# A change to a kernel

A Trainium2 kernel in raw Bass. Each change is traced through the code before it is run; then its result is given, and at the end why.

## The inputs

From the reference program:

~~~python
kernel_name = 'mk_adaln_d1_jaxref_r4_376f7b'
~~~

The reference program's inputs, by name, type and shape:

~~~text
L0_attn_x: float32 [1, 2048, 512]
L0_attn_Q_w: float32 [16, 512, 128]
L0_attn_Q_b: float32 [16, 128]
L0_attn_K_w: float32 [16, 512, 128]
L0_attn_K_b: float32 [16, 128]
L0_attn_V_w: float32 [16, 512, 128]
L0_attn_V_b: float32 [16, 128]
L0_attn_O_w: float32 [16, 128, 512]
L0_attn_O_b: float32 [512]
L0_ffn_Wr: float32 [512, 64]
L0_ffn_router_bias: float32 [64]
L0_ffn_Wg: float32 [64, 512, 128]
L0_ffn_Wu: float32 [64, 512, 128]
L0_ffn_Wd: float32 [64, 128, 512]
L0_ffn_Sg: float32 [2, 512, 512]
L0_ffn_Su: float32 [2, 512, 512]
L0_ffn_Sd: float32 [2, 512, 512]
L0_c: float32 [1, 512]
L0_wmod: float32 [512, 3072]
~~~

## The kernel

This version passes the check below. Parts that the changes do not touch are left out, as marked.

~~~python
from contextlib import ExitStack
import numpy as np
import concourse.bass as bass
from concourse import mybir
F32 = mybir.dt.float32
F32R = mybir.dt.float32r
BF16 = mybir.dt.bfloat16
I32 = mybir.dt.int32
U32 = mybir.dt.uint32
ALU = mybir.AluOpType
ACT = mybir.ActivationFunctionType
AX_X = mybir.AxisListType.X
# ... lines 13 to 21 left out
def adaln_block(nc, x, Q_w, Q_b, K_w, K_b, V_w, V_b, O_w, O_b, Wr, router_bias, Wg, Wu, Wd, Sg, Su, Sd,
                c_in, wmod, out):
    _, S, D = x.shape
    H, _, DH = Q_w.shape
    E, _, HE = Wg.shape
    NS, _, HS = Sg.shape
    TOPK = 4
    CAP = 128
    NT = S // P
    DC = D // P
    QB = S // 512
    TB = 4
# ... lines 34 to 38 left out
    assert DH == P and HE == P and D == 512 and CAP == P
    n2_dram = nc.dram_tensor("n2_dram", [S, D], F32, kind="Internal").ap()
    table_dram = nc.dram_tensor("table_dram", [TRASH + S * TOPK, 1], I32, kind="Internal").ap()
    yb_dram = nc.dram_tensor("yb_dram", [E * CAP, D], F32, kind="Internal").ap()
    with ExitStack() as ctx:
# ... lines 44 to 47 left out
        STRIPS, GENS, PTS = 5, 2, 3
        AHEAD = PTS - 1
        strip = [bank(f"strip{i}") for i in range(STRIPS)]
        gen = [bank(f"gen{i}") for i in range(GENS)]
# ... lines 52 to 54 left out
        acc = keep.place("acc", [P, NT, D], F32)
# ... lines 56 to 61 left out
        ga_bc = keep.place("ga_bc", [P, D], F32)
        gb_bc = keep.place("gb_bc", [P, D], F32)
# ... lines 64 to 106 left out
        n1 = pre.place("n1", [P, 2, TB, D], F32)
        h_tmp = pre.place("h_tmp", [P, DC, 512], F32)
        wmod_sb = pre.place("wmod_sb", [P, DC, 3 * D], F32)
        sc_bc = pre.place("sc_bc", [P, DC, P], F32)
        mod_tmp = pre.place("mod_tmp", [P, 2, D], F32)
        bias_rows = pre.place("bias_rows", [3 * H, P], F32)
        assert pre.at <= scored - D * 4, pre.at
        gob = SbufMap(nc, scored - D * 4).place("gob", [P, D], F32)
# ... lines 115 to 117 left out
        n2 = f.place("n2", [P, 2, TB, D], F32)
# ... lines 119 to 121 left out
        io = SbufMap(nc, f.at - 2 * TB * D * 4)
        xb = io.place("xb", [P, EX, D], F32)
        yb = io.place("yb", [P, EX, D], F32)
# ... lines 125 to 129 left out
        s_hi[1] = f.place("s_hi1", [P, 3, D], F32R)
        s_lo[1] = f.place("s_lo1", [P, 3, D], F32R)
# ... lines 132 to 154 left out
        wd_sb = f.place("wd_sb", [P, EX, D], F32)
        xbT = f.place("xbT", [P, 2, D], F32)
# ... lines 157 to 160 left out
        s_raw = late.place("s_raw", [P, 3, D], F32)
        s_hi[0] = late.place("s_hi0", [P, 3, D], F32R)
        s_lo[0] = late.place("s_lo0", [P, 3, D], F32R)
# ... lines 164 to 181 left out
        for at in (routed_experts_at, early_end - 2 * TB * D * 4):
            g_ = SbufMap(nc, at)
            gath += [g_.place(f"gath{len(gath) + i}", [P, TOPK, D], F32) for i in range(2)]
        c_landed = sem("c_landed")
        mod_landed = [sem(f"mod_landed_{n}") for n in ("sa_ca", "ga", "sb_cb", "gb")]
# ... lines 187 to 211 left out
        n2_stored = [sem(f"n2_stored{i}") for i in range(2)]
        zero_stored = sem("zero_stored")
        logitsT_mm, logitsT_out = sem("logitsT_mm"), sem("logitsT_out")
        logits_mm, r_shift, r_exp, picked_ready, pos_mm, routed = (
            sem("logits_mm"), sem("r_shift"), sem("r_exp"), sem("picked_ready"), sem("pos_mm"), sem("routed"))
# ... lines 217 to 219 left out
        down_done, down_out = sem("down_done"), sem("down_out")
# ... lines 221 to 223 left out
        xb_turned, xbT_ready = sem("xb_turned"), sem("xbT_ready")
# ... lines 225 to 234 left out
            order += [("o", (j - 1) % QB, t) for t in range(TB)]
        NG = len(order)
        G = {u: n for n, u in enumerate(order)}
        HI = {u: n for n, u in enumerate([u for u in order if u[0] in "qkt"])}
        NHI = len(HI)
        G_PRE, HI_PRE = NG - G["q", 0, 0], NHI - HI["q", 0, 0]
        def nth(kind, j, t, h):
            return h * NG + (G_PRE + G[kind, j, t] + 1)
        def nth_hi(kind, j, h):
            return h * NHI + (HI_PRE + HI[kind, j, 0] + 1)
        def bank_of(kind, j, t):
            return gen[G[kind, j, t] % GENS]
        OUTS_END = NG * H + G_PRE
        LN2_STATS = {(1, 7): 0, (3, 13): 2}
        LN2_ROWS = {(2, 5): 0}
        LN2_CHUNKS = {(j, 8 + ch): (j - 2, ch) for j in (2, 3) for ch in range(DC)}
        CHUNK_SCALED, CHUNK_HI, CHUNK_LO = (3, 6), (3, 12), (3, 14)
        def ln2_bank(b, ch):
            return gen[ch % GENS] if b < 2 else strip[ch % 2]
        def ln2_tmp(b, ch):
            return h2_tmp[0 if b == 0 else ch % 2]
        def units(j):
            return TB * (j + 1)
        def strips_before(j):
            return sum(2 * units(i) for i in range(j))
        def turned_before(j):
            return sum(units(i) for i in range(j))
        NSTRIP, NTURN = strips_before(QB), turned_before(QB)
        assert NG % GENS == 0 and NSTRIP % STRIPS == 0
        def score_units(j):
# ... lines 265 to 278 stand in the diff
        assert EU % EX == 0 and EU >= 2 * TB
        ROUTING = {2: [("scores", 0), ("best", 0)], 3: [("scores", 1), ("experts", 0)], 4: [("pick", 0), ("best", 1)],
                   5: [("place", 0)], 6: [("rows", 0), ("experts", 1)], 7: [("pick", 1)], 8: [("place", 1)],
                   9: [("rows", 1)]}
        block = ctx.enter_context(nc.Block())
        @block.sync
        def _(sp):
            sp.dma_start(c_col[:], c_in.rearrange("o (c p) -> p (o c)", p=P),
                         allow_slow_non_contiguous=True).then_inc(c_landed, 16)
            wm = wmod.rearrange("(c p) n -> p c n", p=P)
            xt = x.rearrange("o (t p) d -> p (o t) d", p=P)
            w_dram = [w.rearrange("h (c p) d -> h p c d", p=P) for w in (Q_w, K_w, V_w)]
            w_dram.append(O_w.rearrange("h p (c d) -> h p c d", d=P))
            def load_x(b):
# ... lines 293 to 305 stand in the diff
            sp.dma_start(wmod_sb[:, :, 0:2 * D], wm[:, :, 3 * D:5 * D]).then_inc(mod_landed[2], 16)
            sp.wait_ge(mod_mm, 4)
            sp.dma_start(wmod_sb[:, :, 2 * D:3 * D], wm[:, :, 5 * D:6 * D]).then_inc(mod_landed[3], 16)
            sp.wait_ge(w_split, 3)
            sp.dma_start(raw[3][:], w_dram[3][0]).then_inc(raw_landed[3], 16)
            with sp.Fori(0, H - 1) as h:
                for n in range(4):
                    sp.wait_ge(w_split, h * 4 + (1, 2, 4, 7)[n])
                    sp.dma_start(raw[n][:], w_dram[n][bass.ds(h + 1, 1)].rearrange("o p c d -> (o p) c d")
                                 ).then_inc(raw_landed[n], 16)
            n2v = n2_dram.rearrange("(b t p) d -> b p t d", p=P, t=TB)
            def store_n2(b):
                sp.wait_ge(ln_norm, NT + TB * b + TB)
                sp.dma_start(n2v[b], n2[:, b % 2]).then_inc(n2_stored[b % 2], 16)
            store_n2(0)
            def load_chunk(c):
                if c >= 1:
                    sp.wait_ge(sw_split, c)
                s, cols = c // (SC // NS), slice(c % (SC // NS) * P, c % (SC // NS) * P + P)
                for part, w in ((GATE, Sg), (UP, Su)):
                    sp.dma_start(s_raw[:, part, :].rearrange("p (c h) -> p c h", c=DC),
                                 w[s].rearrange("(c p) h -> p c h", p=P)[:, :, cols]).then_inc(sw_landed, 16)
                sp.dma_start(s_raw[:, DOWN, :], Sd[s][cols, :]).then_inc(sw_landed, 16)
            sp.wait_ge(strip_done, NSTRIP * (H - 1) + strips_before(QB - 1) + units(QB - 1))
            load_chunk(0)
            store_n2(1)
            store_n2(2)
            sp.wait_ge(gen_out, GENS + OUTS_END + TB)
            sp.dma_start(wr_sb[:], Wr.rearrange("(c p) e -> p c e", p=P)).then_inc(wr_landed, 16)
            sp.dma_start(rb_bc[:], router_bias.partition_broadcast(P)).then_inc(rb_landed, 16)
# ... lines 336 to 340 left out
            for c in range(2, MOE_CHUNKS[0]):
# ... lines 342 to 351 left out
            for c in MOE_CHUNKS:
# ... lines 353 to 356 left out
            load_chunk(MOE_CHUNKS[-1] + 1)
# ... lines 358 to 369 left out
            for c in range(MOE_CHUNKS[-1] + 2, SC):
# ... lines 371 to 373 left out
            with sp.Fori(0, NT) as t:
                sp.wait_ge(down_out, t + (NT * (SC - 1) + 1))
# ... lines 376 to 379 left out
        def _(pool):
# ... lines 381 to 383 left out
                ins.then_inc(pool_step, 1)
                pool.wait_ge(pool_step, steps[0])
            def wait_alone(semaphore, value):
                pool.wait_ge(semaphore, value)
                pool.sem_inc(pool_waited, 1)
            link(nc.gpsimd.memset(ident[:], 0.0))
            nc.gpsimd.affine_select(out=ident[:], in_=ident[:], compare_op=ALU.not_equal, fill=1.0, base=0,
                                    pattern=[[-1, P]], channel_multiplier=1).then_inc(consts, 1)
            link(nc.gpsimd.memset(ident_bf[:], 0.0))
            nc.gpsimd.affine_select(out=ident_bf[:], in_=ident_bf[:], compare_op=ALU.not_equal, fill=1.0, base=0,
                                    pattern=[[-1, P]], channel_multiplier=1).then_inc(consts, 1)
            link(nc.gpsimd.memset(mask_bf[:], 0.0))
            nc.gpsimd.affine_select(out=mask_bf[:], in_=mask_bf[:], compare_op=ALU.is_ge, fill=MASKED, base=0,
                                    pattern=[[-1, P]], channel_multiplier=1).then_inc(consts, 1)
            nc.gpsimd.memset(neghalf[:], -0.5).then_inc(consts, 1)
            def ln_scales(base, b):
                pool.wait_ge(ln_stats, base + TB * b + TB)
                tiles = slice(TB * b, TB * b + TB)
                link(nc.gpsimd.tensor_scalar(veps[:, tiles], meanvar[:, tiles, 1], EPS, None, ALU.add))
                nc.gpsimd.tensor_tensor(rstd[:, tiles], veps[:, tiles], neghalf[:, tiles], ALU.pow
                                        ).then_inc(ln_rstd, 1)
            pool.wait_ge(consts, 4)
            def ln_lo(b):
                for ch in range(DC):
                    pool.wait_ge(ln_mod, DC * b + ch + 1)
                    cols = slice(512 * b, 512 * b + 512)
                    nc.gpsimd.tensor_tensor(hT_lo[:, ch, cols], h_tmp[:, ch, :], hT_hi[:, ch, cols].bitcast(F32),
                                            ALU.subtract).then_inc(ln_split, 1)
            ln_scales(0, 0)
            pool.wait_ge(mod_out, 1)
# ... lines 414 to 423 stand in the diff
                pool.wait_ge(w_hi, h * 4 + (n + 1))
                nc.gpsimd.tensor_tensor(w_lo_t[n][:], raw[n][:], w_hi_t[n][:].bitcast(F32), ALU.subtract
                                        ).then_inc(w_split, 1)
            def take_bias(h):
                src = biasT[:].rearrange("p (n h) -> p n h", n=3)[:, :, bass.ds(h, 1)].rearrange("p n o -> p (n o)")
                nc.gpsimd.tensor_copy(bias_now[:], src).then_inc(bias_ready, 1)
            def scale_wo(h):
                pool.wait_ge(raw_landed[3], h * 16 + 16)
                nc.gpsimd.tensor_tensor(raw[3][:].rearrange("p c d -> p (c d)"), raw[3][:].rearrange("p c d -> p (c d)"),
                                        ga_bc[:], ALU.mult).then_inc(wo_scaled, 1)
            pool.wait_ge(gob_ready, 1)
            pool.wait_ge(ln_norm, NT)
            for t in list(range(NT - TB, NT)) + list(range(NT - TB)):
                nc.gpsimd.tensor_tensor(acc[:, t, :], acc[:, t, :], gob[:], ALU.add).then_inc(resid, 1)
            with pool.Fori(0, H - 1) as h:
                scale_wo(h)
                split_lo(3, h)
                split_lo(0, h + 1)
                split_lo(1, h + 1)
                split_lo(2, h + 1)
                take_bias(h + 1)
            scale_wo(H - 1)
            split_lo(3, H - 1)
            for b in range(QB):
                ln_scales(NT, b)
            pool.wait_ge(gen_out, GENS + OUTS_END + TB)
            nc.gpsimd.memset(zeros_i[:], 0).then_inc(consts, 1)
            link(nc.gpsimd.memset(tri_bf[:], 0.0))
            nc.gpsimd.affine_select(out=tri_bf[:], in_=tri_bf[:], compare_op=ALU.is_ge, fill=1.0, base=0,
# ... lines 453 to 468 left out
            pool.wait_ge(n2_stored[0], 32)
            pool.wait_ge(n2_stored[1], 32)
# ... lines 471 to 492 left out
        def _(act):
            act.wait_ge(c_landed, 16)
            nc.scalar.activation(c_exp[:], c_col[:], ACT.Exp, scale=-1.0).then_inc(c_act, 1)
            def ln_modulate(b):
                for ch in range(DC):
# ... lines 498 to 500 left out
                    nc.scalar.activation(hT_hi[:, ch, 512 * b:512 * b + 512], strip[ch][:], ACT.Identity,
                                         bias=modT[:, ch:ch + 1], scale=scale_a[:, ch:ch + 1])
                    nc.scalar.activation(h_tmp[:, ch, :], strip[ch][:], ACT.Identity,
# ... lines 504 to 531 left out
            def turned_hi(j, h, last):
                for kk in range(units(j)):
# ... lines 534 to 538 left out
                    nc.scalar.activation(pT_hi[:, kk % PTS, c0:512], strip[u % STRIPS][:, c0:512], ACT.Copy
# ... lines 540 to 594 left out
            def router_beside(step):
                if step == 0:
# ... lines 597 to 600 left out
                if step == 1:
                    for ch in range(DC):
                        ln2_mod(3, ch)
                if step in (1, 2):
                    for b in (2 * step - 2, 2 * step - 1):
# ... lines 606 to 608 left out
                if step in (2, 3):
                    tiles = slice(NT // 2 * (step - 2), NT // 2 * (step - 1))
                    act.wait_ge(r_shift, step - 1)
                    nc.scalar.activation(scores[:, tiles], prod[:, tiles], ACT.Exp).then_inc(r_exp, 1)
            def shared_units(pairs, gate_up, beside):
                for step, (c, b) in enumerate(pairs):
                    n = c * QB + b
                    shared_silu(n, n % 2, gate_up[n % len(gate_up)][0])
                    if b == 1 and c + 1 < SC:
                        split_chunk_hi(c + 1)
                    shared_hi(n, n % 2)
                    beside(step)
            shared_units(BEFORE, GATE_UP, router_beside)
# ... lines 622 to 632 left out
            for m, c in enumerate(MOE_CHUNKS):
                split_chunk_hi(c + 1)
                with act.Fori(0, QB) as b:
                    first = b * EU + m * QB * EU
                    n = b + c * QB
                    expert_T(first, 0)
                    shared_silu(n, 0, GATE_UP[0][0])
                    for i in range(EU):
                        if i + 1 < EU:
                            expert_T(first + (i + 1), i + 1)
                        expert_silu(first + i, i)
                        if i == 1:
                            shared_hi(n, 0)
            shared_units(AFTER, GATE_UP_AFTER, lambda step: None)
        @block.vector
        def _(dve):
# ... lines 649 to 673 left out
            def ln_normalise(base, b, dst):
                dve.wait_ge(ln_rstd, base // TB + b + 1)
                dve.wait_ge(ln_stats, base + TB * b + TB)
                if b >= 2:
                    dve.wait_ge(ln_turned, base + DC * (b - 2) + DC)
                for t in range(TB):
                    i = TB * b + t
                    nc.vector.tensor_scalar(dst[:, b % 2, t, :], acc[:, i, :], meanvar[:, i, 0:1], rstd[:, i:i + 1],
                                            ALU.subtract, ALU.mult).then_inc(ln_norm, 1)
            def columns(first, src):
# ... lines 684 to 686 left out
                link(nc.vector.tensor_reduce(modT[:, first:first + DC], tmp, AX_X, ALU.add))
            def scale_of(first, dst):
                nc.vector.tensor_scalar(dst[:], modT[:, first:first + DC], 1.0, None, ALU.add).then_inc(mod_out, 1)
# ... lines 690 to 694 left out
            def gen_out_of(kind, j, t, h):
                src = bank_of(kind, j, t)
                if kind in "qkt":
                    dve.wait_ge(gen_hi, nth_hi(kind, j, h))
                else:
                    dve.wait_ge(gen_done, nth(kind, j, t, h))
                if kind == "q":
                    ins = nc.vector.scalar_tensor_tensor(qT_lo[:], src[:], bias_now[:, 0:1], qT_hi[:].bitcast(F32),
                                                         ALU.add, ALU.subtract)
                elif kind == "k":
                    cols = slice(512 * j, 512 * j + 512)
                    ins = nc.vector.scalar_tensor_tensor(kT_lo[:, cols], src[:], bias_now[:, 1:2],
                                                         kT_hi[:, cols].bitcast(F32), ALU.add, ALU.subtract)
                elif kind == "v":
                    ins = nc.vector.tensor_scalar(vT_f[:], src[:], bias_now[:, 2:3], None, ALU.add)
                elif kind == "t":
                    rows = slice(TB * j, TB * j + TB)
                    ins = nc.vector.tensor_tensor(v_lo[:, rows, :], src[:].rearrange("p (t d) -> p t d", t=TB),
                                                  v_hi[:, rows, :].bitcast(F32), ALU.subtract)
                else:
                    i = TB * j + t
                    if t == 0:
                        dve.wait_ge(rinv_ready, h * QB + (1 if j == QB - 1 else j + 2))
                        dve.wait_ge(resid, TB if j == QB - 1 else NT)
                    ins = nc.vector.scalar_tensor_tensor(acc[:, i, :], src[:], rinv[:, i:i + 1], acc[:, i, :],
                                                         ALU.mult, ALU.add)
                ins.then_inc(gen_out, 1)
            def scores_out(j, h):
                for n, (t, ch, w) in enumerate(score_units(j)):
# ... lines 724 to 726 left out
                    nc.vector.tensor_scalar(probs[:, at:at + w], strip[u % STRIPS][:, 0:w], SCALE, None, ALU.mult,
# ... lines 728 to 732 left out
            def ln2_rows(b):
                if b >= 2:
                    dve.wait_ge(n2_stored[b % 2], 16)
                ln_normalise(NT, b, n2)
# ... lines 737 to 748 left out
            def turned_lo(j, h, last):
                for kk in range(units(j)):
# ... lines 751 to 753 left out
                    nc.vector.tensor_tensor(pT_lo[:, kk % PTS, c0:512], strip[u % STRIPS][:, c0:512],
                                            pT_hi[:, kk % PTS, c0:512].bitcast(F32), ALU.subtract
                                            ).then_inc(strip_out, 1)
                    if 0 <= kk - AHEAD < TB:
                        gen_out_of("o", (j - 1) % QB, kk - AHEAD, h)
# ... lines 759 to 766 left out
                    if last and (j, kk) == CHUNK_SCALED:
                        scale_chunk(0)
                    if last and (j, kk) == CHUNK_LO:
                        split_chunk_lo(0)
                for t in range(units(j) - AHEAD, TB):
                    gen_out_of("o", (j - 1) % QB, t, h)
                dve.wait_ge(attn_hi, h * QB + (j + 1))
                nc.vector.tensor_tensor(at_lo[:], pv[:], at_hi[:].bitcast(F32), ALU.subtract).then_inc(attn_split, 1)
                nc.vector.reciprocal(rinv[:, TB * j:TB * j + TB], rsum[:, TB * j:TB * j + TB]).then_inc(rinv_ready, 1)
            def head(h, last):
                for j in range(QB):
                    gen_out_of("t", j, 0, h)
                    scores_out(j, h)
                    if j < QB - 1 or not last:
                        for kind in "qkv":
                            gen_out_of(kind, (j + 1) % QB, 0, h)
                    else:
                        dve.wait_ge(gen_out, nth("t", j, 0, h) + GENS)
                        dve.sem_inc(gen_done, 3)
                        dve.sem_inc(gen_out, 3)
                        ln_stat(NT, 1)
                        ln2_rows(1)
                    turned_lo(j, h, last)
            def split_lo(n):
                dve.wait_ge(w_hi, n + 1)
                nc.vector.tensor_tensor(w_lo_t[n][:], raw[n][:], w_hi_t[n][:].bitcast(F32), ALU.subtract
                                        ).then_inc(w_split, 1)
            def ln_stat_of(b):
                dve.wait_ge(x_landed[b], 16)
                ln_stat(0, b)
# ... lines 797 to 804 stand in the diff
            columns(DC, gen[1])
# ... lines 806 to 822 stand in the diff
            dve.wait_ge(mod_mm, 6)
            columns(4 * DC, strip[4])
            scale_of(4 * DC, scale_b)
            gen_out_of("k", 0, 0, -1)
            dve.wait_ge(ob_landed, 16)
            nc.vector.tensor_tensor(gob[:], ga_bc[:], gob[:], ALU.mult).then_inc(gob_ready, 1)
            dve.wait_ge(mod_mm, 7)
            gate(pv[:], gb_bc)
            gen_out_of("v", 0, 0, -1)
            dve.wait_ge(mod_out, 5)
            dve.wait_ge(gob_ready, 1)
            dve.wait_ge(ln_split, NT)
            dve.wait_ge(c_step, 5)
            dve.wait_ge(rinv_ready, 1)
            dve.sem_inc(strip_out, STRIPS)
            dve.sem_inc(attn_split, 1)
            dve.wait_ge(gen_out, nth("v", 0, 0, -1) + GENS)
            dve.sem_inc(gen_done, TB)
            dve.sem_inc(gen_out, TB)
            with dve.Fori(0, H - 1) as h:
                head(h, False)
            head(H - 1, True)
            dve.wait_ge(rinv_ready, QB * H + 1)
            for t in range(TB):
                dve.wait_ge(gen_done, OUTS_END + t + 1)
                i = NT - TB + t
                nc.vector.scalar_tensor_tensor(acc[:, i, :], gen[t % GENS][:], rinv[:, i:i + 1], acc[:, i, :],
                                               ALU.mult, ALU.add).then_inc(gen_out, 1)
            dve.wait_ge(gen_out, GENS + OUTS_END + TB)
            ln2_rows(2)
            ln_stat(NT, QB - 1)
            def shared_mult(n, buf, up):
                dve.wait_ge(up_done, n + 1)
                dve.wait_ge(silu_done, n + 1)
                nc.vector.tensor_tensor(sil_s[:, buf, :], up[:], sil_s[:, buf, :], ALU.mult).then_inc(hs_whole, 1)
            def shared_lo(n, buf):
                dve.wait_ge(hs_hi_ready, n + 1)
                nc.vector.tensor_tensor(hs_lo[:, buf, :], sil_s[:, buf, :], hs_hi[:, buf, :].bitcast(F32),
                                        ALU.subtract).then_inc(hs_split, 1)
            def shared_out(n, tile, t, downs):
                dve.wait_ge(down_done, n * TB + (t + 1))
                row = acc[:, tile:tile + 1, :] if isinstance(tile, int) else acc[:, bass.ds(tile, 1), :]
                row = row.rearrange("p o d -> p (o d)")
                nc.vector.tensor_tensor(row, downs[t % len(downs)][:], row, ALU.add).then_inc(down_out, 1)
            def shared_units(pairs, gate_up, downs, beside):
                for step, (c, b) in enumerate(pairs + [(None, None)]):
# ... lines 869 to 875 stand in the diff
                        n = c * QB + b
                        shared_mult(n, n % 2, gate_up[n % len(gate_up)][1])
                    if step >= 1:
                        for args in shared_outs[2:4]:
                            shared_out(*args)
                    if c is not None:
                        shared_lo(n, n % 2)
                        if b == 0 and c + 1 < SC:
                            scale_chunk(c + 1)
                        if b == 1 and c + 1 < SC:
                            split_chunk_lo(c + 1)
                    beside(step)
            half = NT // 2
            mx, total, inv, inv4 = r_stat
            t0, t1, t2 = r_tmp
            def tiles_of(s):
                return slice(half * s, half * s + half)
            def wide(t, s):
                return t[:, tiles_of(s)].unsqueeze(2).to_broadcast([P, half, E])
            def in_bank(s):
                return strip[s][:].rearrange("p (t e) -> p t e", e=E)
            def route_scores(s):
                m = tiles_of(s)
                dve.wait_ge(rb_landed, 16)
                dve.wait_ge(logits_mm, 2 * s + 2)
                link(nc.vector.tensor_tensor(scores[:, m], in_bank(s), rb_bc[:].unsqueeze(1).to_broadcast([P, half, E]),
                                             ALU.add))
                link(nc.vector.tensor_reduce(mx[:, m], scores[:, m], AX_X, ALU.max))
                nc.vector.tensor_tensor(prod[:, m], scores[:, m], wide(mx, s), ALU.subtract).then_inc(r_shift, 1)
            def route_best(s):
# ... lines 906 to 936 left out
            def route_place(s):
                m = tiles_of(s)
                dve.wait_ge(pos_mm, s + 1)
                link(nc.vector.tensor_copy(pos[:, m], in_bank(s)))
                for k in range(TOPK):
                    link(nc.vector.tensor_tensor(prod[:, m], onehot[k][:, m], pos[:, m], ALU.mult))
                    link(nc.vector.tensor_reduce(pos_k[:, m, k], prod[:, m], AX_X, ALU.add))
            def route_rows(s):
                m = tiles_of(s)
                link(nc.vector.tensor_scalar(valid[:, m], pos_k[:, m], float(CAP), None, ALU.is_lt))
                link(nc.vector.tensor_tensor(w_top[:, m], w_top[:, m], valid[:, m], ALU.mult))
                link(nc.vector.tensor_scalar(t0[:, m], pos_k[:, m], float(CAP - 1), None, ALU.min))
                link(nc.vector.scalar_tensor_tensor(t1[:, m], idx_f[:, m], float(CAP), t0[:, m], ALU.mult, ALU.add))
                link(nc.vector.tensor_copy(slot_u[:, m], t1[:, m]))
                link(nc.vector.scalar_tensor_tensor(t0[:, m], pos_k[:, m], float(E), idx_f[:, m], ALU.mult, ALU.add))
                link(nc.vector.tensor_copy(t1[:, m], trash_i[:, m]))
                link(nc.vector.tensor_tensor(t0[:, m], t0[:, m], t1[:, m], ALU.subtract))
                link(nc.vector.tensor_tensor(t2[:, m], t0[:, m], valid[:, m], ALU.mult))
                link(nc.vector.tensor_tensor(t0[:, m], t2[:, m], t1[:, m], ALU.add))
                nc.vector.tensor_copy(scat_u[:, m], t0[:, m]).then_inc(routed, 1)
            def ffn_beside(step):
                if step == 0:
                    dve.wait_ge(wr_hi_ready, 1)
                    nc.vector.tensor_tensor(wr_lo[:], wr_sb[:], wr_hi[:].bitcast(F32), ALU.subtract
                                            ).then_inc(wr_split, 1)
                    for ch in range(DC):
                        ln2_lo(2, ch)
                    ln2_rows(3)
                if step == 1:
                    for ch in range(DC):
                        ln2_lo(3, ch)
# ... lines 968 to 981 stand in the diff
                                        ).then_inc(e_h, 1)
            def expert_out(e, i, uses):
                dve.wait_ge(e_down, e + 1)
                dve.wait_ge(yb_stored[i % EX], uses * 16 + 16)
                nc.vector.tensor_tensor(yb[:, i % EX, :], e_out[:], gb_bc[:], ALU.mult).then_inc(yb_ready, 1)
            for m, c in enumerate(MOE_CHUNKS):
                scale_chunk(c + 1)
                split_chunk_lo(c + 1)
                with dve.Fori(0, QB) as b:
                    first = b * EU + m * QB * EU
                    use = b * (EU // EX) + m * QB * (EU // EX)
                    n = b + c * QB
                    for i in range(EU):
                        expert_mult(first + i, i)
                        if i == 0:
                            shared_mult(n, 0, GATE_UP[0][1])
                        if i == 2:
                            shared_lo(n, 0)
                        if i >= 1:
                            expert_out(first + (i - 1), i - 1, use + (i - 1) // EX)
                        if i >= EU - TB + 1:
                            t = i - (EU - TB + 1)
                            shared_out(n, b * TB + t, t, DOWNS)
                    shared_out(n, b * TB + (TB - 1), TB - 1, DOWNS)
                    expert_out(first + (EU - 1), EU - 1, use + (EU - 1) // EX)
            def combine_beside(step):
                if step not in COMBINE:
                    return
                pair = (2 * COMBINE[step], 2 * COMBINE[step] + 1)
                dve.wait_ge(down_out, TB * (UNIT_AFTER + step))
                for k in range(TOPK):
                    for t in pair:
# ... lines 1014 to 1024 left out
            shared_units(AFTER, GATE_UP_AFTER, DOWNS_AFTER, combine_beside)
        @block.tensor
        def _(pe):
# ... lines 1028 to 1031 left out
            def mod_rows(o, part):
                for ch in range(DC):
                    last = nc.tensor.matmul(o[:], sc_bc[:, ch, :], wmod_sb[:, ch, part * D:part * D + D],
                                            start=ch == 0, stop=ch == DC - 1)
                last.then_inc(mod_mm, 1)
            def ln_turn(b):
                for ch in range(DC):
                    if b >= 1:
                        pe.wait_ge(ln_mod, DC * (b - 1) + ch + 1)
                    for t in range(TB):
                        if ch == 0:
                            pe.wait_ge(ln_norm, TB * b + t + 1)
                        last = nc.tensor.transpose(strip[ch][:, P * t:P * t + P], n1[:, b % 2, t, P * ch:P * ch + P],
# ... lines 1045 to 1077 left out
            def score(j, h):
                pe.wait_ge(gen_out, nth("k", j, 0, h - 1 if j == 0 else h) + GENS)
                for n, (t, ch, w) in enumerate(score_units(j)):
                    u = strips_before(j) + n
                    pe.wait_ge(strip_out, h * NSTRIP + (u + 1))
                    o = strip[u % STRIPS]
# ... lines 1084 to 1090 left out
            def turn_and_sum(j, h, last):
                n = units(j)
                pe.wait_ge(row_probs, h * NT + TB * (j + 1))
                def turn(kk):
                    u = strips_before(j) + n + kk
                    pe.wait_ge(strip_out, h * NSTRIP + (u + 1))
                    for t in range(first_col(j, kk) // P, TB):
                        at = row_at[t] + P * kk
                        last = nc.tensor.transpose(strip[u % STRIPS][:, P * t:P * t + P], probs[:, at:at + P], ident[:])
# ... lines 1100 to 1130 left out
            def head(h, last):
                for j in range(QB):
# ... lines 1133 to 1136 left out
                    if j < QB - 1 or not last:
                        for n, kind in enumerate("qkv"):
# ... lines 1139 to 1144 left out
            pe.wait_ge(mod_landed[0], 16)
            mod_rows(gen[0], 0)
            mod_rows(gen[1], 1)
            ln_turn(0)
            pe.wait_ge(mod_landed[1], 16)
            mod_rows(strip[4], 2)
            ln_turn(1)
            pe.wait_ge(mod_landed[2], 16)
# ... lines 1153 to 1157 left out
            mod_rows(strip[4], 1)
            project(1, "k", 0, -1)
            ln_turn(3)
            pe.wait_ge(mod_landed[3], 16)
# ... lines 1162 to 1170 left out
            for t in range(TB):
                pe.wait_ge(gen_out, OUTS_END + t + 1)
                out_project(t, gen[t % GENS])
# ... lines 1174 to 1185 left out
            def turn_logits(b):
# ... lines 1187 to 1189 left out
                for t in range(TB):
                    at = E * (TB * (b % 2) + t)
                    last = nc.tensor.transpose(strip[b // 2][:, at:at + E], logitsT[:, b % 2, P * t:P * t + P],
                                               ident[0:E, 0:E])
                last.then_inc(logits_mm, 1)
            def places(s):
                pe.wait_ge(picked_ready, s + 1)
                mine = slice(half * s, half * s + half)
                last = nc.tensor.matmul(strip[s][:], tri_bf[:], picked[:, mine, :].rearrange("p t e -> p (t e)"),
                                        start=True, stop=True)
                for j in range(half * s + half - 1):
                    first = max(j + 1, half * s)
                    n = half * s + half - first
                    last = nc.tensor.matmul(strip[s][:, E * (first - half * s):512]
                                            .rearrange("p (t e) -> p t e", e=E), ones_bf[:],
                                            picked[:, j:j + 1, :].to_broadcast([P, n, E]), start=False,
                                            stop=True, skip_group_check=True)
                last.then_inc(pos_mm, 1)
            def gate_or_up(o, part, c, b):
                cols = slice(512 * b, 512 * b + 512) if isinstance(b, int) else bass.ds(b * 512, 512)
                for ch in range(DC):
                    w = slice(P * ch, P * ch + P)
                    last = matmul3(o[:], s_hi[c % 2][:, part, w], s_lo[c % 2][:, part, w],
                                   h2T_hi[:, ch, cols], h2T_lo[:, ch, cols], ch == 0, ch == DC - 1)
                return last
            def shared_down(n, c, t, buf, downs):
                if t == 0:
                    pe.wait_ge(hs_split, n + 1)
                tok = slice(P * t, P * t + P)
# ... lines 1219 to 1229 stand in the diff
                        gate, up = gate_up[n % len(gate_up)]
                        if b == 0:
                            pe.wait_ge(sw_split, c + 1)
                        if c == 0:
                            pe.wait_ge(ln_split, NT + DC * (b + 1))
                        if n >= len(gate_up):
                            pe.wait_ge(silu_done, n - len(gate_up) + 1)
                        gate_or_up(gate, GATE, c, b).then_inc(gate_done, 1)
                    if step >= 1:
                        last_c, last_b = pairs[step - 1]
                        for t in range(2):
                            down(last_c * QB + last_b, last_c, t)
                    if c is not None:
                        if n >= len(gate_up):
                            pe.wait_ge(hs_whole, n - len(gate_up) + 1)
                        gate_or_up(up, UP, c, b).then_inc(up_done, 1)
                    if step >= 1:
                        for t in range(2, TB):
                            down(last_c * QB + last_b, last_c, t)
                    beside(step)
            def router_beside(step):
                if step in (0, 1):
                    for ch in range(DC):
                        ln2_turn(2 + step, ch)
                if step == 1:
                    logits(0)
                    logits(1)
                if step == 2:
                    turn_logits(0)
                    turn_logits(1)
                    logits(2)
                    logits(3)
                if step == 3:
                    turn_logits(2)
                    turn_logits(3)
                for part, s in ROUTING.get(step, ()):
# ... lines 1266 to 1272 stand in the diff
                for ch in range(DC):
                    last = nc.tensor.transpose(e_turn[:, P * ch:P * ch + P], xb[:, i % EX, P * ch:P * ch + P], ident[:])
                last.then_inc(xb_turned, 1)
            def expert_gate_up(e, i, uses):
                pe.wait_ge(xbT_ready, e + 2)
                pe.wait_ge(e_landed[i % EX], uses * 48 + 48)
                for n, w in enumerate((wg_sb, wu_sb)):
                    for c in range(DC):
                        last = nc.tensor.matmul(e_gateup[i % 2][:, P * n:P * n + P], w[:, i % EX, c, :],
                                                xbT[:, i % 2, P * c:P * c + P], start=c == 0, stop=c == DC - 1)
                last.then_inc(e_gu, 1)
            def expert_down(e, i):
                pe.wait_ge(e_h, e + 1)
                pe.wait_ge(yb_ready, e + EX)
                nc.tensor.matmul(e_out[:], hE[:, i % 2, :], wd_sb[:, i % EX, :], start=True, stop=True
                                 ).then_inc(e_down, 1)
            pe.wait_ge(pos_mm, 2)
            pe.wait_ge(routed, 2)
            for m, c in enumerate(MOE_CHUNKS):
                pe.wait_ge(sw_split, c + 1)
                with pe.Fori(0, QB) as b:
                    first = b * EU + m * QB * EU
                    use = b * (EU // EX) + m * QB * (EU // EX)
                    n = b + c * QB
                    expert_turn(first, 0, use)
                    pe.wait_ge(silu_done, n)
                    gate_or_up(GATE_UP[0][0], GATE, c, b).then_inc(gate_done, 1)
                    for i in range(EU):
                        if i + 1 < EU:
                            expert_turn(first + (i + 1), i + 1, use + (i + 1) // EX)
                        expert_gate_up(first + i, i, use + i // EX)
                        if i == 0:
                            pe.wait_ge(hs_whole, n)
                            gate_or_up(GATE_UP[0][1], UP, c, b).then_inc(up_done, 1)
                        if i >= 1:
                            expert_down(first + (i - 1), i - 1)
                        if i >= EU - TB:
                            t = i - (EU - TB)
                            pe.wait_ge(down_out, n * TB + (t + 1 - len(DOWNS)))
                            shared_down(n, c, t, 0, DOWNS)
                    expert_down(first + (EU - 1), EU - 1)
            pe.wait_ge(yb_ready, EX + E)
            shared_units(AFTER, GATE_UP_AFTER, DOWNS_AFTER, lambda step: None)
_INS = ["L0_attn_x", "L0_attn_Q_w", "L0_attn_Q_b", "L0_attn_K_w", "L0_attn_K_b", "L0_attn_V_w", "L0_attn_V_b",
        "L0_attn_O_w", "L0_attn_O_b", "L0_ffn_Wr", "L0_ffn_router_bias", "L0_ffn_Wg", "L0_ffn_Wu", "L0_ffn_Wd",
        "L0_ffn_Sg", "L0_ffn_Su", "L0_ffn_Sd", "L0_c", "L0_wmod"]
def kernel(**inputs):
    import concourse.bacc as bacc
    from concourse.bass_utils import run_bass_kernel_spmd
    nc = bacc.Bacc("TRN2", target_bir_lowering=False, num_devices=1)
    arrays, args = {}, []
# ... lines 1324 to 1332 left out
~~~

## The check

Each version is built for the chip and then run in the instruction-level simulator with its race detector on. The run must end, and the outputs must be finite and agree with the reference within bounds. A version can fail by a data race, a semaphore race, a deadlock, NaN or inf, wrong values, a read of memory that it has not written, or a refusal by the build. The simulator fills memory that was never written with NaN and refuses most reads of bytes that still belong to an earlier tile.

## Change 1, to the kernel above

~~~diff
--- before.py
+++ after.py
@@ -265,14 +265,15 @@
             return [(t, ch, 512 if ch < j else (t + 1) * P) for t in range(TB) for ch in range(j + 1)]
         def first_col(j, kk):
             return max(0, kk - TB * j) * P
-        MOE_CHUNKS = (4,)
+        MOE_CHUNKS = (4, 5)
         BEFORE = [(c, b) for c in range(MOE_CHUNKS[0]) for b in range(QB)]
         AFTER = [(c, b) for c in range(MOE_CHUNKS[-1] + 1, SC) for b in range(QB)]
         EU = E // (len(MOE_CHUNKS) * QB)
         UNIT_AFTER = (MOE_CHUNKS[-1] + 1) * QB
-        COMBINE = {step: pair for pair, step in enumerate((1, 2, 3, 4, 6, 7, 8, 9))}
+        COMBINE = {step: pair for pair, step in enumerate(range(1, NT // 2 + 1))}
         GATE, UP, DOWN = range(3)
         GATE_UP, DOWNS = [(strip[3], strip[4])], [gen[1], pv]
+        DOWNS_BEFORE = DOWNS + [strip[2], gen[0]]
         GATE_UP_AFTER, DOWNS_AFTER = GATE_UP + [(strip[2], gen[0])], DOWNS + strip[0:2]
         e_turn, e_gateup, e_out = gen[0], strip[0:2], strip[2]
         r_logitsT = (strip[2], gen[0])
@@ -293,13 +294,13 @@
                 sp.dma_start(acc[:, TB * b:TB * b + TB, :], xt[:, TB * b:TB * b + TB, :]).then_inc(x_landed[b], 16)
             for n, bias in enumerate((Q_b, K_b, V_b)):
                 sp.dma_start(bias_rows[H * n:H * n + H, :], bias).then_inc(rows_landed, 16)
+            sp.dma_start(wmod_sb[:, :, 0:2 * D], wm[:, :, 0:2 * D]).then_inc(mod_landed[0], 16)
             load_x(0)
-            sp.dma_start(wmod_sb[:, :, 0:2 * D], wm[:, :, 0:2 * D]).then_inc(mod_landed[0], 16)
             load_x(1)
-            sp.dma_start(wmod_sb[:, :, 2 * D:3 * D], wm[:, :, 2 * D:3 * D]).then_inc(mod_landed[1], 16)
             for n in range(3):
                 sp.dma_start(raw[n][:], w_dram[n][0]).then_inc(raw_landed[n], 16)
             load_x(2)
+            sp.dma_start(wmod_sb[:, :, 2 * D:3 * D], wm[:, :, 2 * D:3 * D]).then_inc(mod_landed[1], 16)
             load_x(3)
             sp.dma_start(gob[:], O_b.partition_broadcast(P)).then_inc(ob_landed, 16)
             sp.wait_ge(mod_mm, 3)
@@ -414,10 +415,10 @@
             nc.gpsimd.tensor_copy(bias_now[:], biasT[:].rearrange("p (n h) -> p n h", n=3)[:, :, 0]
                                   ).then_inc(bias_ready, 1)
             ln_scales(0, 1)
+            ln_scales(0, 2)
             ln_lo(0)
-            ln_scales(0, 2)
+            ln_scales(0, 3)
             ln_lo(1)
-            ln_scales(0, 3)
             ln_lo(2)
             ln_lo(3)
             def split_lo(n, h):
@@ -797,8 +798,8 @@
             dve.wait_ge(mod_mm, 1)
             nc.vector.tensor_copy(biasT[:], pv[:, 0:3 * H]).then_inc(mod_out, 1)
             ln_stat_of(0)
+            ln_stat_of(1)
             ln_normalise(0, 0, n1)
-            ln_stat_of(1)
             dve.wait_ge(mod_mm, 2)
             columns(0, gen[0])
             dve.wait_ge(mod_mm, 3)
@@ -806,17 +807,17 @@
             scale_of(DC, scale_a)
             dve.wait_ge(mod_out, 2)
             dve.sem_inc(gen_out, GENS)
+            ln_stat_of(2)
             ln_normalise(0, 1, n1)
+            ln_normalise(0, 2, n1)
             for n in range(3):
                 split_lo(n)
-            ln_stat_of(2)
+            ln_stat_of(3)
+            ln_normalise(0, 3, n1)
+            gen_out_of("q", 0, 0, -1)
             dve.wait_ge(mod_mm, 4)
             gate(strip[4][:], ga_bc)
             dve.sem_inc(mod_out, 1)
-            ln_normalise(0, 2, n1)
-            ln_stat_of(3)
-            gen_out_of("q", 0, 0, -1)
-            ln_normalise(0, 3, n1)
             dve.wait_ge(mod_mm, 5)
             columns(3 * DC, pv)
             dve.sem_inc(mod_out, 1)
@@ -869,7 +870,7 @@
                     if step >= 1:
                         pc, pb = pairs[step - 1]
                         pn = pc * QB + pb
-                        shared_outs = [(pn, pb * TB + t, t, downs) for t in range(TB)]
+                        shared_outs = [(pn, pb * TB + t, t, downs if pn >= QB else DOWNS) for t in range(TB)]
                         for args in shared_outs[0:2]:
                             shared_out(*args)
                     if c is not None:
@@ -968,14 +969,14 @@
                 for part, s in ROUTING.get(step, ()):
                     {"scores": route_scores, "best": route_best, "experts": route_experts, "pick": route_pick,
                      "place": route_place, "rows": route_rows}[part](s)
-            shared_units(BEFORE, GATE_UP, DOWNS, ffn_beside)
-            dve.wait_ge(n2_stored[0], 32)
-            dve.wait_ge(n2_stored[1], 32)
             dve.sem_inc(xb_turned, EX)
             dve.sem_inc(yb_ready, EX)
             dve.sem_inc(gath_free, GATHS)
             for i in range(EX):
                 dve.sem_inc(yb_stored[i], 16)
+            shared_units(BEFORE, GATE_UP, DOWNS_BEFORE, ffn_beside)
+            dve.wait_ge(n2_stored[0], 32)
+            dve.wait_ge(n2_stored[1], 32)
             def expert_mult(e, i):
                 dve.wait_ge(e_silu, e + 1)
                 nc.vector.tensor_tensor(hE[:, i % 2, :], e_gateup[i % 2][:, P:2 * P], sil_e[:, i % 2, :], ALU.mult
@@ -1219,11 +1220,14 @@
                 matmul3(downs[t % len(downs)][:], hs_hi[:, buf, tok], hs_lo[:, buf, tok], s_hi[c % 2][:, DOWN, :],
                         s_lo[c % 2][:, DOWN, :], True, True).then_inc(down_done, 1)
             def shared_units(pairs, gate_up, downs, beside):
+                first = pairs[0][0] * QB
                 def down(n, c, t):
+                    banks = downs if n >= QB else DOWNS
                     uses = n * TB + t
-                    if uses >= len(downs):
-                        pe.wait_ge(down_out, uses - len(downs) + 1)
-                    shared_down(n, c, t, n % 2, downs)
+                    if uses >= len(DOWNS):
+                        lag = len(banks) if n > max(first, QB) else len(DOWNS)
+                        pe.wait_ge(down_out, uses - lag + 1)
+                    shared_down(n, c, t, n % 2, banks)
                 for step, (c, b) in enumerate(pairs + [(None, None)]):
                     if c is not None:
                         n = c * QB + b
@@ -1266,7 +1270,7 @@
                     if part == "pick":
                         places(s)
             pe.wait_ge(gen_out, GENS + OUTS_END + TB)
-            shared_units(BEFORE, GATE_UP, DOWNS, router_beside)
+            shared_units(BEFORE, GATE_UP, DOWNS_BEFORE, router_beside)
             def expert_turn(e, i, uses):
                 pe.wait_ge(xb_landed[i % EX], uses * 16 + 16)
                 pe.wait_ge(xbT_ready, e + 1)
~~~

### Trace

1. The diff in order, without judgement.
- `MOE_CHUNKS = (4, 5)`: changes AFTER, EU, UNIT_AFTER and the expert loops.
- COMBINE: steps 1..8 instead of 1,2,3,4,6,7,8,9.
- `DOWNS_BEFORE = DOWNS + [strip[2], gen[0]]`: four PSUM banks gen[1], pv, strip[2], gen[0].
- SP: wmod part 0 load first, `mod_landed[1]` load after `load_x(2)`.
- Pool: `ln_scales(0, 2)` before `ln_lo(0)`, `ln_scales(0, 3)` before `ln_lo(1)`.
- DVE prelude: statistics and normalisations earlier, `gate(strip[4][:], ga_bc)` later.
- DVE `shared_outs`: DOWNS for pn < QB, otherwise `downs`.
- DVE: `sem_inc` of xb_turned, yb_ready, gath_free, yb_stored moved ahead of `shared_units(BEFORE, ...)`; the n2_stored waits stay behind it.
- PE `down`: bank choice and lag; PE BEFORE call takes DOWNS_BEFORE.

2. Shapes. LN2 block indices and ROUTING match S = 2048, so QB = 4 and NT = 16. `in_bank` packs half = 8 tiles by E into 512, so E = 64. EU was 16 and is now 64 // 8 = 8. `EU >= 2 * TB` is 8 >= 8. xb plus yb fill the n2 area of 8 rows of D, so EX = 4 and 8 % 4 = 0. The last expert index is 7 + 3*8 + 32 = 63. COMBINE's old step 9 and new step 8 fit SC = 8: AFTER becomes chunks 6, 7, with steps 0..8.

3. Prelude: can it lock? `ln_normalise(0, 2)` needs ln_rstd 3 (ln_stats 12, from `ln_stat_of(2)` just ahead) and ln_turned 4 from `ln_turn(0)`, which needs only ln_norm 4. `split_lo` needs w_hi 3; the old DVE order needed the same before `ln_normalise(0, 2)`, so ACT produces w_hi ahead of modulating block 2, which is the first that needs `ln_lo(1)`. Pool reaches `ln_scales(0, 3)` after `ln_lo(0)`, and DVE supplies ln_stats 16 without `ln_lo(1)`. `ln_normalise(0, 3)` needs ln_turned 8 from `ln_turn(1)`, which follows `mod_rows(strip[4], 2)`, waiting only for a load.

4. The later `gate(strip[4][:], ga_bc)` keeps strip[4] busy longer. PE rewrites it in `mod_rows(strip[4], 1)`; the waits around it and the q projection lie in left-out lines 1153 to 1157. The visible order has k projection after that rewrite; whether q precedes the mod_out wait is not printed. No fault can be shown there.

5. SP load order: no wait lies between the moved loads, and each has its own semaphore. Destination columns are distinct, and the overwrite of columns 0:2D still follows `sp.wait_ge(mod_mm, 3)`. Closed.

6. `down` in BEFORE. n = 3, t = 2, 3 are uses 14 (gen[1]) and 15 (pv). n = 4: use 16, lag 2, wait 15, covers use 14; use 17 waits 16; use 18 (strip[2]) and 19 (gen[0]) wait 17 and 18. n = 5: use 20, lag 4, wait 17, covers use 16 on gen[1]. n = 15: use 63 goes to `DOWNS_BEFORE[3]` = gen[0] after waiting 60. DVE picks the same bank through `downs[t % len(downs)]`. The router's use of strip[2] and gen[0] as r_logitsT ends with the turns at step 3, ahead of the first new use at step 5; the wait inside `turn_logits` is in left-out lines.

7. What does PE do with these banks right after use 63? `e_turn` is gen[0]. PE issues `down(15, 3, 3)` into gen[0], then waits `pos_mm` 2, `routed` 2, `sw_split` 5, then in `expert_turn(0, 0, 0)` `xb_landed[0]` 16 and `xbT_ready` 1, and transposes into `e_turn`. The reader of use 63 is DVE's `shared_out` at step 16, which needs down_done 64 and signals down_out 64. Which of those waits implies down_out 64?
- pos_mm is PE's own; routed comes from DVE step 9; sw_split 5 comes from chunk 4's split at DVE step 13 (c = 3, b = 1). All precede step 16.
- PE's last down_out wait was 60.
- xb_landed: formerly the gather could start only after DVE's `sem_inc(xb_turned, EX)`, which stood behind all of BEFORE. Now that increment stands ahead of BEFORE, and the gather no longer has to wait for all of BEFORE.
- xbT_ready 1 is a starting credit given in unprinted lines. ACT's own BEFORE work ends with shared_hi(15), which precedes down 15, so ACT's program order does not cover it.
So the transpose into gen[0] and the DVE read of gen[0] are unordered on the printed lines. The Trainium skill's PSUM page says two engines on one bank and quadrant must be separated by a semaphore, and raises a collision otherwise. The transposes also overwrite partial data meant for acc.

8. strip[2] as `e_out`: `expert_down(0)` waits `e_h` 1, incremented by DVE's `expert_mult` after the step 16 outputs in its in-order queue. That bank is ordered even though yb_ready is credited early. The contrast shows that only gen[0] has lost its edge.

9. Early credits and memory: xb lies over n2. Pool waits `n2_stored` 32 on both semaphores, and the gather depends on routing, which follows logits of block 3 and hence PE's last n2 transposes. That closes. yb is written by DVE itself after its n2 waits.

10. Expert loop with EU = 8: PE issues downs at i = 4..7; DVE outputs t = 0..2 at i = 5..7, and t = 3 afterwards. PE's t = 3 waits n*4 + 2. No cycle. AFTER starts with n = 24, lag 2: use 96 waits 95, use 98 (strip[0]) waits 97; n = 25 uses lag 4. Consistent.

11. COMBINE. Pair 7 (tiles 14, 15) is now at step 8, where `beside(8)` comes after `shared_outs`. The SP store waits `down_out >= t + 113`, that is 127 and 128 for tiles 14 and 15, both reached before the combine writes those acc rows. Formerly pair 7 was at step 9 and the last outputs at step 12. Lines 376 to 379 may hold another wait; as printed, the store reads acc rows while DVE still updates them. This is a second unordered pair, and the same class.

12. Weighing. Two places lose their order: gen[0] between DVE's last BEFORE output and the first expert transpose, met first, and acc tiles 14 and 15 against the output store. Either could be closed only by an unprinted wait (a late xbT_ready credit, or a combine wait in SP). Nothing suggests a hang or a build refusal. The forecast is that a data race is reported, most likely on gen[0].

Verdict before the run: it fails with a data race (chance of passing: 23 in 100).

### Result

The version failed with a data race.

~~~text
PsumBankConflict: PSUM bank conflict (core 0): DVE READ(gen0) and the earlier PE WRITE(gen0) both use PSUM bank 5, partitions 0-31, and nothing orders them: the earlier instruction is PE instruction #10433 and engine DVE is only synchronized with PE instructions through #10429.
Prior Instruction I-6928 :  PE Matmult out=[dt.float32@gen0_set+384:[[512, 128], [1, 128]]] in=[dt.float32@ident_50_set:[[128, 128], [1, 128]], dt.float32@xb_108_set+384:[[2048, 128], [1, 128]]] start_tensor_calc=True stop_tensor_calc=True is_transpose=True tile_size=(128, 128) tile_position=(0, 0)  update:S[xb_turned]++1
Current Instruction I-3477 : DVE TensorTensor wait:S[down_done]>=64 out=[dt.float32@acc_49_set+7680:[[8192, 128], [1, 512]]] in=[dt.float32@gen0_set:[[512, 128], [1, 512]], dt.float32@acc_49_set+7680:[[8192, 128], [1, 512]]] op=AluOpType.add  update:S[down_out]++1
~~~

## Trying a fix

Step 7: PE's fourth transpose, #10433, overwrites `gen[0]`, bank 5, while DVE's `down_done` 64 output into acc tile 15 (7680 / 512) reads it. `down_out` 64 restores the edge and keeps the early credits. Step 11's late `COMBINE` pair is mended too.

~~~diff
--- before.py
+++ after.py
@@ -271,5 +271,5 @@
         EU = E // (len(MOE_CHUNKS) * QB)
         UNIT_AFTER = (MOE_CHUNKS[-1] + 1) * QB
-        COMBINE = {step: pair for pair, step in enumerate(range(1, NT // 2 + 1))}
+        COMBINE = {step: pair for pair, step in enumerate(range(NT // 2))}
         GATE, UP, DOWN = range(3)
         GATE_UP, DOWNS = [(strip[3], strip[4])], [gen[1], pv]
@@ -1293,4 +1293,5 @@
             pe.wait_ge(pos_mm, 2)
             pe.wait_ge(routed, 2)
+            pe.wait_ge(down_out, TB * QB * MOE_CHUNKS[0])
             for m, c in enumerate(MOE_CHUNKS):
                 pe.wait_ge(sw_split, c + 1)
~~~

PE waits for 4 * 4 * 4 = 64 outputs, which DVE produces from issued downs alone, so no cycle arises. Pairs 0 to 7 now combine at steps 0 to 7, so tiles 14 and 15 are complete before their step 8 outputs raise `down_out` to 127 and 128. The risks are an unprinted gather wait that cannot be met by step 0, and a further overlap exposed by the early credits or by EU = 8. Both look less likely than a pass. Chance of passing: 77 in 100.

The patched version passed the check.

The patched version passed; it was not run on a chip. The `down_out` 64 wait cures the fault and keeps the early credits; it gives up overlap of the first expert transposes with DVE's last BEFORE output. No run tested the `COMBINE` hunk alone. "`COMBINE` pair is mended too" guessed at left-out lines 376 to 379, which may already order the store; the hunk gives up the step without a combine before pair 0.

## Why change 1 failed

The deciding rule, in the message and on the Trainium skill's PSUM page, is that two engines on one bank and quadrant need a semaphore between them.

On a chip (not run) the missing edge is exposed to a collision error and wrong data, or to a transpose overwriting the result before it is read.

Before the change BEFORE's downs used only `gen[1]` and `pv`, and DVE gave the `xb_turned` credit after BEFORE.

The trace in hindsight. The forecast of a data race on `gen[0]` was right, and step 7 decided it: use 63 on that bank and the last `down_out` wait of 60. Its reading of the gather and of the `xbT_ready` credit rested on left-out lines; the message confirms the missing order.

Step 12's "Two places lose their order" and step 11's "This is a second unordered pair" claim more than was shown. The message names only `gen[0]`, and left-out lines may order the store behind the combine. The patched version moves `COMBINE` as well, so its pass does not show that the store was at fault.

Step 4's doubt about the later `gate` is settled for the simulator, since the patched version keeps it and passes. The message's strides confirm step 2's EX = 4 and NT = 16.

To carry over. When a change adds PSUM banks to a rotation or moves a credit earlier, take the last use of each bank concerned and find what orders its next writer in the following phase after the reader: a wait that implies the read is done, directly or through other engines.
